# A change to a kernel

A Trainium2 kernel in Tile for eight cores. Each change is traced through the code before it is run; then its result is given, and at the end why.

## The inputs

From the reference program:

~~~python
kernel_name = 'mk_seq_preln_d1_jaxref_r8_403096'
~~~

The reference program's inputs, by name, type and shape, before any split over the cores:

~~~text
L0_attn_inputs: bfloat16 [8, 1024, 128]
L0_attn_ln_gamma: bfloat16 [128]
L0_attn_ln_beta: bfloat16 [128]
L0_attn_Wq: bfloat16 [16, 16]
L0_attn_bq: bfloat16 [16]
L0_attn_Wk: bfloat16 [16, 16]
L0_attn_bk: bfloat16 [16]
L0_attn_Wv: bfloat16 [16, 16]
L0_attn_bv: bfloat16 [16]
L0_attn_Wp: bfloat16 [16, 16]
L0_attn_u_bias: bfloat16 [8, 16]
L0_attn_v_bias: bfloat16 [8, 16]
L0_attn_Wo: bfloat16 [128, 128]
L0_attn_bo: bfloat16 [128]
L0_ffn_Wr1: bfloat16 [128, 64]
L0_ffn_br1: bfloat16 [64]
L0_ffn_ln_scale: bfloat16 [64]
L0_ffn_ln_bias: bfloat16 [64]
L0_ffn_Wr2: bfloat16 [64, 8]
L0_ffn_br2: bfloat16 [8]
L0_ffn_W1: bfloat16 [8, 128, 1024]
L0_ffn_b1: bfloat16 [8, 1024]
L0_ffn_W2: bfloat16 [8, 512, 128]
L0_ffn_b2: bfloat16 [8, 128]
~~~

## The kernel

This version passes the check below. Parts that the changes do not touch are left out, as marked.

~~~python
import math
import numpy as np
import concourse.bass as bass
import concourse.tile as tile
from concourse import mybir
BF = mybir.dt.bfloat16
F32 = mybir.dt.float32
AF = mybir.ActivationFunctionType
OP = mybir.AluOpType
AX = mybir.AxisListType
S, E, H, DH, NT = 1024, 128, 8, 16, 8
NEX, FF = 8, 512
ISC = 1.0 / math.sqrt(128.0)
NPRE = 0
BOUND2 = 64.0 * 75.0 * 75.0
def input_shard_spec():
    return {"L0_attn_inputs": (("core_a", "core_b", "hbm"), None, None)}
def _consts():
    import ml_dtypes
    bf = ml_dtypes.bfloat16
    p = np.arange(128)
    h, c = p // 16, p % 16
    ident = np.eye(128)
    bd = (h[:, None] == h[None, :]).astype(float)
    P0 = np.zeros((128, 2, 128))
    P1 = np.zeros((128, 2, 128))
    P2 = np.zeros((128, 2, 128))
    for i in range(128):
        g, hl = divmod(h[i], 4)
        P0[i, g, 32 * hl + c[i]] = 1
        P1[i, g, 32 * hl + 16 + c[i]] = 1
        if c[i] % 2 == 1:
            P2[i, g, 32 * hl + 16 + c[i] - 1] = -1
        else:
            P2[i, g, 32 * hl + 16 + c[i] + 1] = 1
    selE = np.zeros((128, 4))
    for r in range(128):
        if r % 32 < 16:
            selE[r, r // 32] = 1
    M = (p[:, None] > p[None, :]).astype(float)
    emask = np.ones((128, 64))
    emask[127, 56:64] = 0
    sel8 = np.zeros((128, 8))
    sel8[p, h] = 1
    rep = np.zeros((128, 128))
    rep[c, p] = 1
    small = np.concatenate(
        [ident, bd, rep, P1.reshape(128, 256), P2.reshape(128, 256),
         -P2.reshape(128, 256), P0.reshape(128, 256), M, selE, emask, sel8], axis=1)
    offs = {}
    o = 0
    for n, w in [("ident", 128), ("bd", 128), ("rep", 128), ("P1", 256), ("P2", 256), ("P2n", 256), ("P0", 256),
                 ("M", 128), ("selE", 4), ("emask", 64), ("sel8", 8)]:
        offs[n] = (o, w)
        o += w
    div = np.exp(np.arange(0, E, 2, dtype=np.float32) * np.float32(-math.log(10000.0) / E)).astype(np.float64)
    w = div[p // 2]
    n = np.arange(1026)
    C = np.cos(w[:, None] * n)
    Sn = np.sin(w[:, None] * n)
    PE = np.where((p % 2 == 0)[:, None], Sn, C)[:, :1024]
    trig = np.stack([C[:, 1023::-1], Sn[:, 1023::-1], C[:, 1:1025], Sn[:, 1:1025], PE])
    return small.astype(bf), offs, trig.astype(bf), ident.astype(np.float32)
def kernel(tc, ins, outs):
    nc = tc.nc
    out = outs[0][:, :, :]
    I = {k.replace("L0_attn_", "a_").replace("L0_ffn_", "f_"): v[(slice(None),) * len(v.shape)] for k, v in ins.items()}
    V, A, G, T, SY = nc.vector, nc.scalar, nc.gpsimd, nc.tensor, nc.sync
# ... lines 69 to 73 left out
    with ExitStack() as ctx:
        pool = ctx.enter_context(tc.sbuf_pool(name="pers", bufs=1))
        ps = ctx.enter_context(tc.psum_pool(name="ps", bufs=1))
        def sc(shape, dt=F32):
            return ps.tile(shape, dt, name="sc", tag="sc", bufs=3)
        def acc(shape, dt=F32):
            return ps.tile(shape, dt, name="acc", tag="acc", bufs=1)
        def cxt(shape, dt=F32):
            return ps.tile(shape, dt, name="cx", tag="cx", bufs=1)
        def t_(shape, dt, name):
            return pool.tile(shape, dt, name=name, tag=name)
        work = ctx.enter_context(tc.sbuf_pool(name="work", bufs=1))
        manual = ExitStack()
        manual.enter_context(tc.manual_schedule())
# ... lines 88 to 92 left out
        for hf in range(2):
# ... lines 94 to 101 left out
        A.activation(out=junk[:, 0:1], in_=eps[:, 1:2], func=AF.Sqrt)
# ... lines 103 to 108 left out
        trigs = [work.tile([128, 1024], BF, name="trig%d" % i, tag="gg", bufs=4) for i in range(4)] + [t_([128, 1024], BF, "trig4")]
# ... lines 110 to 112 left out
        for i in (4, 0, 1):
            SY.dma_start(out=trigs[i][:], in_=trig_d[i])
        def con(n):
            o, w = offs[n]
            return cs[:, o:o + w]
# ... lines 118 to 121 left out
        big = pool.tile([128, 16384], BF, name="w1r", tag="big", bufs=1)
# ... lines 123 to 145 left out
        SY.dma_start(out=w2[:], in_=I["f_W2"].rearrange("e (c f) d -> f e c d", f=128))
        ident = con("ident")
        bd3 = con("bd").rearrange("p (h d) -> p h d", h=8)
        st0 = t_([128, NT, 6], F32, "st0")
        mv0 = t_([128, NT, 2], F32, "mv0")
        r0 = t_([128, NT], F32, "r0")
        z = work.tile([128, 2048], BF, name="zq", tag="gT", bufs=3)[:, 0:1024].rearrange("p (t e) -> p t e", t=NT)
        xnT = t_([128, 1032], BF, "xnT")
# ... lines 154 to 159 left out
        wqp = t_([128, 128], BF, "wqp")
        a = t_([128, 1032], BF, "a")
        tCA, tSA, tCB, tSB = [work.tile([128, 1032], BF, name=n, tag=n, bufs=1) for n in ("tCA", "tSA", "tCB", "tSB")]
        QA = t_([128, 2, 1024], BF, "QA")
        QB = t_([128, 2, 1024], BF, "QB")
        K = t_([128, 2, 1032], BF, "K")
        pbias = t_([128, 2, 2], F32, "pbias")
        Vt = t_([128, NT, 8, 32], BF, "Vt")
        Vs = t_([128, NT, 8, 16], BF, "Vs")
        G.memset(wpad[:], 0.0)
        G.memset(xnT[:, 1024:1032], 0.0)
        G.memset(a[:, 1024:1032], 0.0)
        G.memset(tCB[:, 1024:1032], 0.0)
        G.memset(tSB[:, 1024:1032], 0.0)
        G.memset(K[:, :, 1024:1032], 0.0)
        G.memset(Vt[:, 0:3], 0.0)
        def ln_stats(src, t0, t1, st, mv):
            for t in range(t0, t1):
                V.bn_stats(out=st[:, t, :], in_=src[:, t, :])
            for t in range(t0, t1):
                V.bn_aggr(out=mv[:, t, :], in_=st[:, t, :])
        wr_ps = acc([128, 64])
        T.matmul(wr_ps[:], lhsT=con("rep")[0:16, :], rhs=ws[:].rearrange("p w d -> p (w d)"), start=True, stop=True)
        rw_ps = sc([128, 6], BF)
        T.transpose(rw_ps[:], rows[:], ident[0:6, 0:6])
        def sqrt_r0(hf):
            ts = slice(4 * hf, 4 * hf + 4)
            A.activation(out=r0[:, ts], in_=mv0[:, ts, 1], func=AF.Sqrt, scale=1.0 + 1e-5, bias=eps[:, 0:1])
        def scale_z(hf):
            ts = slice(4 * hf, 4 * hf + 4)
            V.reciprocal(out=r0[:, ts], in_=r0[:, ts])
            for t in range(4 * hf, 4 * hf + 4):
                V.tensor_scalar(out=z[:, t], in0=x_sb[:, t], scalar1=mv0[:, t, 0:1], scalar2=r0[:, t:t + 1], op0=OP.subtract, op1=OP.mult)
        def trans_z(hf):
            zp = sc([128, 4, 128], BF)
            for t in range(4):
                T.transpose(zp[:, t], z[:, 4 * hf + t], ident)
            A.activation(out=xnT[:, 512 * hf:512 * hf + 512].rearrange("e (p t) -> e t p", t=4), in_=zp[:], func=AF.Identity,
                         scale=colf[:, 0:1], bias=colf[:, 1:2])
        ln_stats(x_sb, 0, 4, st0, mv0)
        sqrt_r0(0)
        ln_stats(x_sb, 4, 8, st0, mv0)
        A.activation(out=wrep[:], in_=wr_ps[:].rearrange("p (w d) -> p w d", w=4), func=AF.Copy)
        sqrt_r0(1)
        for dst, i in ((wbd[:, 3], 3), (wbd[:, 0], 0), (wpad[:, 0, :, 0:16], 0), (wpad[:, 1, :, 0:16], 1), (wbd[:, 2], 2)):
            G.tensor_tensor(out=dst, in0=bd3, in1=wrep[:, i, :].unsqueeze(1).broadcast_to([128, 8, 16]), op=OP.mult)
        G.memset(Vt[:, 3:8], 0.0)
        G.memset(Vt[:, :, :, 16:17], 1.0)
        scale_z(0)
        V.tensor_copy(out=colf[:, 0:6], in_=rw_ps[:])
        V.tensor_tensor(out=colb[:, 2:3], in0=colf[:, 4:5], in1=colf[:, 3:4], op=OP.add)
        V.tensor_tensor(out=colb[:, 0:1], in0=colf[:, 4:5], in1=colf[:, 2:3], op=OP.add)
        V.tensor_copy(out=colb[:, 1:2], in_=colf[:, 5:6])
        wT_ps = sc([128, 2, 128], BF)
        for i in range(2):
            T.transpose(wT_ps[:, i], wbd[:, 3 - 3 * i].rearrange("p h d -> p (h d)"), ident)
        A.activation(out=wT[:], in_=wT_ps[:], func=AF.Copy)
        trans_z(0)
        wqp_ps = acc([128, 129])
        T.matmul(wqp_ps[:, 0:128], lhsT=wT[:, 1], rhs=wT[:, 0], start=True, stop=True, skip_group_check=True)
        T.matmul(wqp_ps[:, 128:129], lhsT=wT[:, 0], rhs=colb[:, 2:3], start=False, stop=True, skip_group_check=True)
        scale_z(1)
        V.tensor_copy(out=wqp[:], in_=wqp_ps[:, 0:128])
        V.tensor_copy(out=colf[:, 7:8], in_=wqp_ps[:, 128:129])
        trans_z(1)
        H2 = [slice(0, 512), slice(512, 1024)]
        def P(n, g):
            return con(n)[:, 128 * g:128 * g + 128]
        def wg(i, g):
            return wpad[:, i, 4 * g:4 * g + 4].rearrange("p h d -> p (h d)")
        def projA(hf):
            ap_ = sc([128, 512])
            T.matmul(ap_[:], lhsT=wqp[:], rhs=xnT[:, H2[hf]], start=True, stop=True)
            A.activation(out=a[:, H2[hf]], in_=ap_[:], func=AF.Identity, bias=colf[:, 7:8])
        def mulB(sl):
            V.tensor_tensor(out=tCB[:, sl], in0=a[:, sl], in1=trigs[2][:, sl], op=OP.mult)
            V.tensor_tensor(out=tSB[:, sl], in0=a[:, sl], in1=trigs[3][:, sl], op=OP.mult)
        def mulA(hf):
            sl = H2[hf]
            G.tensor_tensor(out=tCA[:, sl], in0=a[:, sl], in1=trigs[0][:, sl], op=OP.mult)
            G.tensor_tensor(out=tSA[:, sl], in0=a[:, sl], in1=trigs[1][:, sl], op=OP.mult)
        def projK(g, hf, al=acc):
            sl = H2[hf]
            kp = al([128, 512])
            T.matmul(kp[:], lhsT=wg(1, g), rhs=xnT[:, sl], start=True, stop=False)
            T.matmul(kp[:], lhsT=P("P1", g), rhs=trigs[4][:, sl], start=False, stop=True)
            V.tensor_scalar(out=K[:, g, sl], in0=kp[:], scalar1=pbias[:, g, 1:2], scalar2=None, op0=OP.add)
        def projQ(g, A_, hf, al=acc):
            sl = H2[hf]
            qp = al([128, 512])
            rs = sl if A_ else slice(512 * hf + 1, 512 * hf + 513)
            T.matmul(qp[:], lhsT=wg(0, g), rhs=xnT[:, sl], start=True, stop=False)
            T.matmul(qp[:], lhsT=P("P1", g), rhs=(tCA if A_ else tCB)[:, rs], start=False, stop=False)
            T.matmul(qp[:], lhsT=P("P2" if A_ else "P2n", g), rhs=(tSA if A_ else tSB)[:, rs], start=False, stop=True)
            dst = (QA if A_ else QB)[:, g, sl]
            if al is acc:
                V.tensor_scalar(out=dst, in0=qp[:], scalar1=pbias[:, g, 0:1], scalar2=None, op0=OP.add)
            else:
                A.activation(out=dst, in_=qp[:], func=AF.Identity, bias=pbias[:, g, 0:1])
        projA(0)
        projA(1)
        A.activation(out=junk[:, 1:2], in_=a[:, 1023:1024], func=AF.Exp)
        mulA(0)
        pb_ps = acc([128, 2, 2])
        for g in range(2):
            T.matmul(pb_ps[:, g, :], lhsT=P("P0", g), rhs=colb[:, 0:2], start=(g == 0), stop=True, skip_group_check=True)
        mulB(H2[0])
        V.tensor_copy(out=pbias[:], in_=pb_ps[:])
        mulB(slice(512, 520))
        projK(0, 1, sc)
        projQ(0, False, 0, sc)
        projK(0, 0)
        mulA(1)
        wv = wbd[:, 2].rearrange("p h d -> p (h d)")
        bv4 = bvb[:].unsqueeze(1).broadcast_to([128, 32, 16])
        def projV(s, hfs=(0, 1)):
            for hf in hfs:
                vp = acc([128, 4, 128])
                for t in range(4):
                    if s == 0:
                        cl = xnT[:, 512 * hf + 128 * t:512 * hf + 128 * t + 128]
                    else:
                        cl = xnT[:, 512 * hf + t + 1:512 * hf + t + 510:4]
                    T.matmul(vp[:, t], lhsT=cl, rhs=wv, start=(t == 0), stop=True, skip_group_check=True)
                dst = Vt[:, 4 * hf:4 * hf + 4, :, 0:16] if s == 0 else Vs[:, 4 * hf:4 * hf + 4]
                V.tensor_tensor(out=dst.rearrange("p t h d -> p (t h) d"), in0=vp[:].rearrange("p t (h d) -> p (t h) d", h=8), in1=bv4, op=OP.add)
        prod = t_([128, 2, 1024], BF, "prod")
        Es = t_([128, NT, 8], F32, "Es")
        xbo = t_([128, NT, 128], F32, "xbo")
        x2 = t_([128, NT, 128], F32, "x2")
        Mi = t_([128, 128], mybir.dt.int16, "Mi")
        Mb = Mi[:].unsqueeze(1).broadcast_to([128, 8, 128])
        sdp = {}
        def sd_prod(g):
            V.tensor_tensor(out=prod[:, g], in0=QA[:, g], in1=K[:, g, 1:1025], op=OP.mult)
        def sd_mm():
            ep = acc([128, NT, 8])
            sdp[0] = ep
            for t in range(NT):
                o = 512 * (t // 4) + t % 4
                for g in range(2):
                    T.matmul(ep[:, t, 4 * g:4 * g + 4], lhsT=prod[:, g, o:o + 509:4], rhs=con("selE"), start=(t == 0 and g == 0), stop=True, skip_group_check=True)
            A.activation(out=Es[:], in_=ep[:], func=AF.Exp, scale=ISC)
        def sd_mask():
            V.tensor_tensor(out=Es[:], in0=Es[:], in1=con("emask").rearrange("p (t h) -> p t h", t=NT), op=OP.mult)
        sqt = {}
        sqs = {}
        nrm = t_([128, 4], F32, "nrm")
        nr1 = t_([1, 4], F32, "nr1")
        flag = t_([1, 1], mybir.dt.int32, "flag")
        def bound_sq(i):
            src = [a[:, 0:1024], QA[:, 0], QA[:, 1], K[:, 0, 0:1024], K[:, 1, 0:1024]][i]
            if i // 2 not in sqt:
                sqt[i // 2] = work.tile([128, 2048], BF, name="sq", tag="gT", bufs=3)
            sqs[i] = sqt[i // 2][:, 1024 * (i % 2):1024 * (i % 2) + 1024]
            V.tensor_tensor(out=sqs[i], in0=src, in1=src, op=OP.mult)
        bps = {}
        def bound_mm():
            bp = acc([128, 3, 8, 8])
            for t in range(NT):
                for i in range(5):
                    o = ((i + 1) // 2, 4 * ((i + 1) % 2)) if i else (0, 0)
                    w = 4 if i else 8
                    T.matmul(bp[:, o[0], t, o[1]:o[1] + w], lhsT=sqs[i][:, 128 * t:128 * t + 128], rhs=con("selE") if i else con("sel8"),
                             start=(t == 0 and i == 0), stop=True, skip_group_check=True)
            V.tensor_reduce(out=nrm[:, 0:3], in_=bp[:].rearrange("p i t h -> p i (t h)"), op=OP.max, axis=AX.X)
        def bound_fin():
            np_ = acc([1, 3, 128])
            for i in range(3):
                T.transpose(np_[:, i], nrm[:, i:i + 1], id32[:])
            V.tensor_reduce(out=nr1[:, 0:3], in_=np_[:], op=OP.max, axis=AX.X)
            V.tensor_tensor(out=nr1[:, 1:2], in0=nr1[:, 1:2], in1=nr1[:, 2:3], op=OP.mult)
            V.scalar_tensor_tensor(out=nr1[:, 3:4], in0=nr1[:, 0:1], scalar=8.0, in1=nr1[:, 1:2], op0=OP.mult, op1=OP.add)
            V.tensor_scalar(out=flag[:], in0=nr1[:, 3:4], scalar1=BOUND2, scalar2=None, op0=OP.is_le)
        w1p = t_([128, NEX, 2 * FF], BF, "w1p")
        def prep_w1(e, j):
            sl_ = slice(512 * j, 512 * j + 512)
            G.tensor_tensor(out=w1p[:, e, sl_], in0=w1[:, e, sl_], in1=w1c[:, e, sl_], op=OP.subtract)
            if j == 1:
                SY.dma_start(out=w1p[0:1, e], in_=I["f_b1"][e:e + 1, :])
        def segs_of(qf, kt):
            d = kt - 4 * qf
            if 0 <= d < 4:
                sg = []
                if d > 0:
                    sg.append((QB, 0, 0, 128 * d))
                if d < 3:
                    sg.append((QA, 128 * d, 128 * (d + 1), 512 - 128 * (d + 1)))
                return sg, 384
            return [(QA if d < 0 else QB, 0, 0, 512)], 512
        pts = {}
        def score_mm(qf, g, kt, prs):
            q0 = 512 * qf
            segs, n = segs_of(qf, kt)
            sps = {pr: sc([128, 2, 512]) for pr in prs}
            for si, (Qx, po, qo, w) in enumerate(segs):
                for pr in prs:
                    for j in range(2):
                        rr = slice(64 * pr + 32 * j, 64 * pr + 32 * j + 32)
                        T.matmul(sps[pr][:, j, po:po + w], lhsT=K[rr, g, 128 * kt:128 * kt + 128], rhs=Qx[rr, g, q0 + qo:q0 + qo + w],
                                 start=(si == 0), stop=True, skip_group_check=True)
            return sps
        def score_exp(qf, g, kt, pr, sp):
            n = segs_of(qf, kt)[1]
            pt_ = work.tile([128, 1032], BF, name="pt", tag="pt", bufs=8)
            pt = pt_[:, 0:1024].rearrange("p (j q) -> p j q", j=2)
            A.activation(out=pt[:, :, 0:n], in_=sp[:, :, 0:n], func=AF.Exp, scale=ISC)
            qc = 128 * kt - 1 - 512 * qf
            if 0 <= qc < 512:
                G.memset(pt[0:1, :, qc:qc + 1], 0.0)
            pts[qf, g, kt, 2 * pr] = pt[:, 0]
            pts[qf, g, kt, 2 * pr + 1] = pt[:, 1]
        def diag_mm(qf, g, pr, Qx):
            sx = sc([128, 2, 512])
            for t in range(4):
                for j in range(2):
                    rr = slice(64 * pr + 32 * j, 64 * pr + 32 * j + 32)
                    tt = slice(512 * qf + 128 * t, 512 * qf + 128 * t + 128)
                    T.matmul(sx[:, j, 128 * t:128 * t + 128], lhsT=K[rr, g, tt], rhs=Qx[rr, g, tt], start=(t == 0), stop=True, skip_group_check=True)
            return sx
        def diag_sel(sa_, sb_):
            V.copy_predicated(out=sa_[:].rearrange("p j (t q) -> p (j t) q", t=4), mask=Mb, data=sb_[:].rearrange("p j (t q) -> p (j t) q", t=4))
        def diag_exp(qf, g, pr, sa_):
            pt = work.tile([128, 8, 128], BF, name="ptd", tag="ptd", bufs=4)
            A.activation(out=pt[:].rearrange("p a q -> p (a q)"), in_=sa_[:].rearrange("p j q -> p (j q)"), func=AF.Exp, scale=ISC)
            G.affine_select(out=pt[:], in_=pt[:], pattern=[[0, 8], [-1, 128]], compare_op=OP.not_equal, fill=0.0, base=-1, channel_multiplier=1)
            for j in range(2):
                pts[qf, g, "d", 2 * pr + j] = pt[:, 4 * j:4 * j + 4].rearrange("p t q -> p (t q)")
        cxs = {}
        cTs = {}
        def pv(qf, g, u, first, last):
            if first:
                cxs[qf, g] = cxt([128, 512])
            cx = cxs[qf, g]
            if u == "d":
                sgl = [(4 * qf + t, 128 * t, 128 * t, 128) for t in range(4)]
            else:
                sgl = [(u, po, qo, w) for (_, po, qo, w) in segs_of(qf, u)[0]]
            for si, (kt, po, qo, w) in enumerate(sgl):
                for hl in range(4):
                    T.matmul(cx[32 * hl:32 * hl + 32, qo:qo + w], lhsT=Vt[:, kt, 4 * g + hl, :], rhs=pts[qf, g, u, hl][:, po:po + w],
                             start=(first and si == 0), stop=last, skip_group_check=True)
            if last:
                if g == 0:
                    cTs[qf] = work.tile([128, 2, 512], BF, name="cT", tag="cT", bufs=2)
                V.tensor_copy(out=cTs[qf][:, g], in_=cx[:])
        def copy(hf, out, in_):
            if hf:
                A.activation(out=out, in_=in_, func=AF.Copy)
            else:
                V.tensor_copy(out=out, in_=in_)
        cnT = [t_([128, 4, 128], BF, "cnT%d" % i) for i in range(2)]
        evs = [t_([128, 4, 8, 16], F32, "ev%d" % i) for i in range(2)]
        def sd_ev(qf):
            ts = slice(4 * qf, 4 * qf + 4)
            ev = evs[qf]
            G.tensor_tensor(out=ev[:].rearrange("p t h d -> p (t h) d"), in0=Vs[:, ts].rearrange("p t h d -> p (t h) d"),
                            in1=Es[:, ts].rearrange("p t h -> p (t h)").unsqueeze(2).broadcast_to([128, 32, 16]), op=OP.mult)
        def post_a(qf):
            for _ in post_ag(qf):
                pass
        def post_ag(qf):
            cT = cTs[qf]
            ts = slice(4 * qf, 4 * qf + 4)
            ev = evs[qf]
            ctp = acc([128, 4, 8, 32], BF)
# ... lines 426 to 428 left out
            den = work.tile([128, 4, 8], F32, name="den", tag="den", bufs=2)
            V.tensor_tensor(out=den[:], in0=ctp[:, :, :, 16], in1=Es[:, ts], op=OP.add)
            V.reciprocal(out=den[:], in_=den[:])
            V.tensor_tensor(out=ev[:].rearrange("p t h d -> p (t h) d"), in0=ctp[:, :, :, 0:16].rearrange("p t h d -> p (t h) d"),
                            in1=ev[:].rearrange("p t h d -> p (t h) d"), op=OP.add)
            cn = work.tile([128, 4, 128], BF, name="cn", tag="cn", bufs=2)
            V.tensor_tensor(out=cn[:].rearrange("p t (h d) -> p (t h) d", h=8), in0=ev[:].rearrange("p t h d -> p (t h) d"),
                            in1=den[:].rearrange("p t h -> p (t h)").unsqueeze(2).broadcast_to([128, 32, 16]), op=OP.mult)
            yield
            cnp = acc([128, 4, 128], BF)
# ... lines 439 to 447 left out
        def late_prep():
            V.tensor_copy(out=wr1f[:], in_=wr1[:])
            V.memset(wr2[:], 0.0)
            for i in range(2):
                V.tensor_scalar(out=wr2[64 * i:64 * i + 64, i], in0=wr2b[64 * i:64 * i + 64, :], scalar1=0.5, scalar2=None, op0=OP.mult)
            V.tensor_scalar(out=wr2g[:], in0=wr2[:], scalar1=2.0, scalar2=None, op0=OP.mult)
            V.tensor_copy(out=lnc[:], in_=lncb[:])
        zT1 = [t_([128, 512], BF, "zT1_%d" % i) for i in range(2)]
        wTs = [t_([8, 512], BF, "wTs_%d" % i) for i in range(2)]
        wdr = [nc.dram_tensor("wdr%d" % i, [8, 512], BF) for i in range(2)]
        wbc = [t_([128, 8, 512], BF, "wbc%d" % i) for i in range(2)]
        def rt(n, shape, dt=F32):
            return work.tile(shape, dt, name=n, tag=n, bufs=1)
        def rsqrt4(dst, src, e):
            V.tensor_scalar(out=dst, in0=src, scalar1=e, scalar2=None, op0=OP.add)
            G.tensor_tensor(out=dst, in0=dst, in1=mhalf[:, 0:4], op=OP.pow)
        def post_b(hf):
            ts = slice(4 * hf, 4 * hf + 4)
            op_ = acc([128, 4, 128])
            for t in range(4):
                T.matmul(op_[:, t], lhsT=cnT[hf][:, t], rhs=wo[:], start=(t == 0), stop=True, skip_group_check=True)
            V.tensor_tensor(out=x2[:, ts], in0=op_[:], in1=xbo[:, ts], op=OP.add)
        def router(hf):
            for _ in router_g(hf):
                pass
# ... lines 473 to 547 left out
        def gate(hf, e):
            z = work.tile([128, 512], BF, name="ze", tag="ze", bufs=3)
            G.tensor_tensor(out=z[:], in0=wbc[hf][:, e], in1=zT1[hf][:], op=OP.mult)
            ze[hf, e] = z
        hxt = pool.tile([128, 16384], BF, name="hx", tag="big", bufs=1)
        hx = hxt[:, 0:4096 * max(NPRE, 1)].rearrange("p (e j c q) -> p e j c q", e=max(NPRE, 1), j=2, c=4)
        def pre(e, j, c):
            if j == 0 and (0, e) not in ze:
                gate(0, e)
            xp = acc([128, 512])
            T.matmul(xp[:], lhsT=w1p[:, e, 512 * j + 128 * c:512 * j + 128 * c + 128], rhs=(zT1[0] if j else ze[0, e])[:], start=True, stop=True)
            V.tensor_copy(out=hx[:, e, j, c], in_=xp[:])
        def keep_busy(w=512):
            dp = acc([128, 512])
            T.matmul(dp[:, 0:w], lhsT=ident, rhs=cs[:, 0:w], start=True, stop=True)
        ys = {}
        def second(hf, e, gT, cs_):
            yp = ys[hf]
            for t in range(4):
                for c in cs_:
                    T.matmul(yp[:, t], lhsT=gT[:, c, 128 * t:128 * t + 128], rhs=w2[:, e, c], start=False, stop=(e == NEX - 1 and c == 3), skip_group_check=True)
        def begin(hf):
            ys[hf] = cxt([128, 4, 128])
            for t in range(4):
                T.matmul(ys[hf][:, t], lhsT=wTs[hf][:, 128 * t:128 * t + 128], rhs=b2s[:], start=(t == 0), stop=False, skip_group_check=True)
        def gtile():
            return work.tile([128, 2048], BF, name="gT", tag="gT", bufs=3)[:].rearrange("p (c q) -> p c q", c=4)
        def expert_pre(e):
            gT = gtile()
            for cc in range(2):
                gg = work.tile([128, 1024], BF, name="gg", tag="gg", bufs=4)[:].rearrange("p (c q) -> p c q", c=2)
                A.activation(out=gg, in_=hx[:, e, 1, 2 * cc:2 * cc + 2], func=AF.Gelu_apprx_tanh)
                V.tensor_tensor(out=gT[:, 2 * cc:2 * cc + 2], in0=gg, in1=hx[:, e, 0, 2 * cc:2 * cc + 2], op=OP.mult)
            second(0, e, gT, range(4))
        def expert(hf, e, mid):
# ... lines 583 to 585 left out
            for cc in range(2):
# ... lines 587 to 592 left out
                gg = work.tile([128, 1024], BF, name="gg", tag="gg", bufs=4)[:].rearrange("p (c q) -> p c q", c=2)
                A.activation(out=gg, in_=xg[:], func=AF.Gelu_apprx_tanh)
                xl = sc([128, 2, 512])
                for j in range(2):
                    c = 2 * cc + j
                    T.matmul(xl[:, j], lhsT=w1p[:, e, 128 * c:128 * c + 128], rhs=ze[hf, e][:], start=True, stop=True)
                V.tensor_tensor(out=gT[:, 2 * cc:2 * cc + 2], in0=xl[:], in1=gg, op=OP.mult)
            return gT
        mine = t_([128, NT * 128], BF, "mine")
        every = [hxt[:, 8192:12288].rearrange("p (r f) -> p r f", r=8)] * 2
        def finish(hf):
            sl = slice(512 * hf, 512 * hf + 512)
            V.tensor_tensor(out=mine[:, sl].rearrange("p (t e) -> p t e", t=4), in0=ys[hf][:], in1=x2[:, 4 * hf:4 * hf + 4], op=OP.add)
            with tc.collective(replica_groups=[list(range(8))], shared_outs=[every[hf]], sems=1) as cc:
                (recv,) = cc.sems
                cc.remote_dma_broadcast_einops(every[hf], mine[:, sl], remote_sem=recv, repeat="R p f -> S p R f")
                cc.wait_inc(recv, 16, acquire=[every[hf]])
            SY.dma_start(out=out.rearrange("r (h p t) e -> h p r (t e)", h=2, p=128)[hf], in_=every[hf])
        units = []
        for qf in range(2):
            for g in range(2):
                kts = [4, 5, 6, 7, 0, 1, 2, 3] if qf == 0 else [0, 1, 2, 3, 4, 5, 6, 7]
                for i, kt in enumerate(kts):
                    units.append((qf, g, kt, i))
        if True:
            w1l = [(prep_w1, (i // 2, i % 2)) for i in range(16)]
            def xbo_():
                G.tensor_tensor(out=xbo[:], in0=x_sb[:], in1=bob[:].unsqueeze(1).broadcast_to([128, NT, 128]), op=OP.add)
            def mi_():
                V.tensor_copy(out=Mi[:], in_=con("M"))
            half0 = {0: (projQ, (0, True, 0)), 1: (projV, (0, (1,))), 2: (projV, (0, (0,))), 3: (projK, (1, 1)), 4: (projQ, (1, False, 0)), 5: (projK, (1, 0)),
                     6: (projQ, (1, True, 0)), 7: (projQ, (0, True, 1)), 8: (projQ, (1, True, 1)), 9: (projQ, (0, False, 1)), 10: (projQ, (1, False, 1)),
                     11: (projV, (1, (0,))), 12: (projV, (1, (1,))), 13: (sd_mm, ()), 14: (bound_mm, ()), 16: (bound_fin, ())}
            dve0 = {0: (mi_, ()), 1: (mulB, (slice(520, 1024),)), 2: (xbo_, ()), 3: (bound_sq, (0,)), 6: (bound_sq, (3,)), 7: (sd_prod, (0,)), 8: (bound_sq, (1,)),
                    9: (bound_sq, (4,)), 10: (sd_prod, (1,)), 11: (bound_sq, (2,)), 12: (late_prep, ()), 14: (sd_mask, ()), 15: (sd_ev, (0,)), 20: (sd_ev, (1,))}
            pre_l = [(e, 1, c) for e in range(NPRE) for c in range(4)] + [(e, 0, c) for e in range(NPRE) for c in range(4)]
            def stage0():
                yield from post_ag(0)
                yield
                post_b(0)
                yield from router_g(0)
            chain = None
            zready = wready = False
            steps = 0
            pend = []
            for n, (qf, g, kt, i) in enumerate(units):
                if i not in (2, 5):
                    sps = score_mm(qf, g, kt, (0, 1))
                    for pr in range(2):
                        score_exp(qf, g, kt, pr, sps[pr])
                else:
                    pr = i // 4
                    sp0 = score_mm(qf, g, kt, (0,))[0]
                    score_exp(qf, g, kt, 0, sp0)
                    sa_ = diag_mm(qf, g, pr, QA)
                    diag_sel(sa_, sb_)
                    sp1 = score_mm(qf, g, kt, (1,))[1]
                    score_exp(qf, g, kt, 1, sp1)
                    diag_exp(qf, g, pr, sa_)
                while len(pend) > 1:
                    pv(*pend.pop(0))
                pend.append((qf, g, kt, i == 0, False))
                if i == 7:
                    pend.insert(len(pend) - 1, (qf, g, "d", False, False))
                    pend[-1] = (qf, g, kt, False, True)
                if n == 18:
                    chain = stage0()
                if chain is not None and next(chain, "end") == "end":
                    chain = None
                    wready = True
                if 4 <= n and w1l:
                    f, args = w1l.pop(0)
                    f(*args)
                for d in (half0, dve0):
                    if n in d:
                        f, args = d.pop(n)
                        f(*args)
                if n >= 23:
                    for _ in range(-(-len(pre_l) // (32 - n))):
                        if pre_l and (pre_l[0][1] == 1 or wready):
                            pre(*pre_l.pop(0))
                if i in (1, 4):
                    sb_ = diag_mm(qf, g, i // 3, QB)
            while pend:
                pv(*pend.pop(0))
            for a_ in pre_l:
                pre(*a_)
            if chain is not None:
                for _ in chain:
                    pass
            assert not half0 and not dve0 and not w1l
        manual.close()
        rv = nc.values_load(flag[0:1, 0:1], min_val=0, max_val=1)
        with tc.If(rv < 1, label="rowmax"):
            MM = hxt[:, 0:2048].bitcast(mybir.dt.int16)
            DD = hxt[:, 2048:4096].bitcast(mybir.dt.int16)
            G.memset(MM, 1)
            G.memset(DD, 0)
            G.affine_select(out=MM, in_=MM, pattern=[[1, 2048]], compare_op=OP.is_gt, fill=0, base=-1024, channel_multiplier=-1)
            G.affine_select(out=DD, in_=DD, pattern=[[1, 2048]], compare_op=OP.not_equal, fill=1, base=-1025, channel_multiplier=-1)
            cnn = hxt[:, 4096:4352].rearrange("p (h d) -> p h d", h=8)
            G.memset(cnn, 0.0)
            G.memset(cnn[:, :, 16:17], 1.0)
            G.memset(Es[:], 0.0)
            for qt in range(NT):
                qs = slice(128 * qt, 128 * qt + 128)
                ms = slice(1024 - 128 * qt, 2048 - 128 * qt)
                cc8 = work.tile([128, 8], F32, name="cc8", tag="cc8", bufs=2)
                cp = acc([128, 8])
                for g in range(2):
                    T.matmul(cp[:, 4 * g:4 * g + 4], lhsT=prod[:, g, qs], rhs=con("selE"), start=(g == 0), stop=True, skip_group_check=True)
                V.tensor_copy(out=cc8[:], in_=cp[:])
                for h in range(H):
                    g, hl = divmod(h, 4)
                    rr = slice(32 * hl, 32 * hl + 32)
                    sA, sB = sc([128, 1024]), sc([128, 1024])
# ... lines 709 to 711 left out
                    sS = work.tile([128, 2048], BF, name="sS", tag="gT", bufs=3)[:].bitcast(F32)
# ... lines 713 to 715 left out
                    mx = work.tile([128, 2], F32, name="mx", tag="mx", bufs=2)
                    V.tensor_reduce(out=mx[:, 0:1], in_=sS, op=OP.max, axis=AX.X)
                    V.tensor_scalar(out=mx[:, 0:1], in0=mx[:, 0:1], scalar1=-ISC, scalar2=None, op0=OP.mult)
                    pb = hxt[:, 5120:6144]
                    A.activation(out=pb, in_=sS, func=AF.Exp, scale=ISC, bias=mx[:, 0:1], accum_out=mx[:, 1:2])
                    V.reciprocal(out=mx[:, 1:2], in_=mx[:, 1:2])
                    pp = acc([128, 8, 128], BF)
                    for kt in range(8):
                        T.transpose(pp[:, kt], pb[:, 128 * kt:128 * kt + 128], ident)
                    pT = hxt[:, 6144:7168].rearrange("p (k q) -> p k q", k=8)
                    V.tensor_copy(out=pT, in_=pp[:])
                    co = acc([128, 16])
                    for kt in range(8):
                        T.matmul(co[:], lhsT=pT[:, kt], rhs=Vt[:, kt, h, 0:16], start=(kt == 0), stop=(kt == 7))
                    V.tensor_scalar(out=cnn[:, h, 0:16], in0=co[:], scalar1=mx[:, 1:2], scalar2=None, op0=OP.mult)
                cp2 = acc([128, 2, 128], BF)
                for g in range(2):
# ... lines 733 to 739 left out
            for e in range(NPRE):
                ze.pop((0, e))
                for r in range(8):
                    pre(e, r // 4, r % 4)
        A.activation(out=junk[0:1, 3:4], in_=cTs[1][0:1, 0, 0:1], func=AF.Gelu_apprx_tanh)
        def stage1():
            yield from post_ag(1)
            yield
            post_b(1)
            yield from router_g(1)
        chain = stage1()
        begin(0)
        for e in range(NPRE):
            expert_pre(e)
            for _ in range(3):
                next(chain, None)
        prev = None
        todo = [(0, e) for e in range(NPRE, NEX)] + [(1, e) for e in range(NEX)]
        for hf, e in todo:
            if hf == 1 and e == 0:
# ... lines 760 to 762 left out
            def mid():
                if hf == 0:
                    with tc.high_priority():
                        for _ in range(4):
                            next(chain, None)
                if nxt and nxt[0][0] == hf:
                    gate(*nxt[0])
            gT = expert(hf, e, mid)
            if prev is not None:
                second(*prev, range(4))
                if prev[1] == NEX - 1:
# ... lines 774 to 779 left out
~~~

## The check

Each version is built for the chip and then run in the instruction-level simulator with its race detector on. The run must end, and the outputs must be finite and agree with the reference within bounds. A version can fail by a data race, a semaphore race, a deadlock, NaN or inf, wrong values, a read of memory that it has not written, or a refusal by the build. The simulator fills memory that was never written with NaN and refuses most reads of bytes that still belong to an earlier tile. Tile gives a tile its slot at its first write; tiles of one tag take their slots in the order in which the code first writes them, while other ready work may be reordered; a deadlock over slots is found when the kernel is built. The race detector takes semaphore waits and drains, with what follows from them, as order. Queue order serves between TensorE's matmuls and transposes, except in the row-tile case below; on another engine it does not order a compute instruction's write after an earlier compute instruction's read, whatever the distance. It also counts as data races, when nothing orders them, two engines on one PSUM bank and 32-partition quadrant, reads included; two matmuls from different row tiles of one tiling mode into one bank and quadrant; and two Pool instructions in which different Q7 cores both read or both write the same 16 partitions, the cores being counted from each operand's start partition. A wait on an engine's compute instruction covers its earlier compute instructions. Most reads of SBUF or PSUM bytes last written under another tensor's name are refused, padding included.

## Change 1, to the kernel above

~~~diff
--- before.py
+++ after.py
@@ -37,7 +37,6 @@
     for r in range(128):
         if r % 32 < 16:
             selE[r, r // 32] = 1
-    M = (p[:, None] > p[None, :]).astype(float)
     emask = np.ones((128, 64))
     emask[127, 56:64] = 0
     sel8 = np.zeros((128, 8))
@@ -46,11 +45,11 @@
     rep[c, p] = 1
     small = np.concatenate(
         [ident, bd, rep, P1.reshape(128, 256), P2.reshape(128, 256),
-         -P2.reshape(128, 256), P0.reshape(128, 256), M, selE, emask, sel8], axis=1)
+         -P2.reshape(128, 256), P0.reshape(128, 256), selE, emask, sel8], axis=1)
     offs = {}
     o = 0
     for n, w in [("ident", 128), ("bd", 128), ("rep", 128), ("P1", 256), ("P2", 256), ("P2n", 256), ("P0", 256),
-                 ("M", 128), ("selE", 4), ("emask", 64), ("sel8", 8)]:
+                 ("selE", 4), ("emask", 64), ("sel8", 8)]:
         offs[n] = (o, w)
         o += w
     div = np.exp(np.arange(0, E, 2, dtype=np.float32) * np.float32(-math.log(10000.0) / E)).astype(np.float64)
@@ -287,8 +286,6 @@
         Es = t_([128, NT, 8], F32, "Es")
         xbo = t_([128, NT, 128], F32, "xbo")
         x2 = t_([128, NT, 128], F32, "x2")
-        Mi = t_([128, 128], mybir.dt.int16, "Mi")
-        Mb = Mi[:].unsqueeze(1).broadcast_to([128, 8, 128])
         sdp = {}
         def sd_prod(g):
             V.tensor_tensor(out=prod[:, g], in0=QA[:, g], in1=K[:, g, 1:1025], op=OP.mult)
@@ -339,52 +336,58 @@
                 SY.dma_start(out=w1p[0:1, e], in_=I["f_b1"][e:e + 1, :])
         def segs_of(qf, kt):
             d = kt - 4 * qf
-            if 0 <= d < 4:
-                sg = []
-                if d > 0:
-                    sg.append((QB, 0, 0, 128 * d))
-                if d < 3:
-                    sg.append((QA, 128 * d, 128 * (d + 1), 512 - 128 * (d + 1)))
-                return sg, 384
-            return [(QA if d < 0 else QB, 0, 0, 512)], 512
+            if d < 0:
+                return [(0, 128, QA, 0, 512)]
+            if d > 3:
+                return [(0, 128, QB, 0, 512)]
+            b = 128 * d
+            sg = [(0, 64, QB, 0, b)] if d else []
+            return sg + [(64, 64, QB, 0, b + 64), (0, 64, QA, b, 512 - b), (64, 64, QA, b + 64, 448 - b)]
         pts = {}
-        def score_mm(qf, g, kt, prs):
+        def score_mm(qf, g, kt):
             q0 = 512 * qf
-            segs, n = segs_of(qf, kt)
-            sps = {pr: sc([128, 2, 512]) for pr in prs}
-            for si, (Qx, po, qo, w) in enumerate(segs):
-                for pr in prs:
+            sps = {pr: sc([128, 2, 512]) for pr in range(2)}
+            seen = set()
+            for k0, kn, Qx, qo, w in segs_of(qf, kt):
+                for pr in range(2):
                     for j in range(2):
                         rr = slice(64 * pr + 32 * j, 64 * pr + 32 * j + 32)
-                        T.matmul(sps[pr][:, j, po:po + w], lhsT=K[rr, g, 128 * kt:128 * kt + 128], rhs=Qx[rr, g, q0 + qo:q0 + qo + w],
-                                 start=(si == 0), stop=True, skip_group_check=True)
+                        T.matmul(sps[pr][k0:k0 + kn, j, qo:qo + w], lhsT=K[rr, g, 128 * kt + k0:128 * kt + k0 + kn], rhs=Qx[rr, g, q0 + qo:q0 + qo + w],
+                                 start=k0 not in seen, stop=True, skip_group_check=True)
+                seen.add(k0)
             return sps
         def score_exp(qf, g, kt, pr, sp):
-            n = segs_of(qf, kt)[1]
             pt_ = work.tile([128, 1032], BF, name="pt", tag="pt", bufs=8)
             pt = pt_[:, 0:1024].rearrange("p (j q) -> p j q", j=2)
-            A.activation(out=pt[:, :, 0:n], in_=sp[:, :, 0:n], func=AF.Exp, scale=ISC)
-            qc = 128 * kt - 1 - 512 * qf
+            A.activation(out=pt, in_=sp[:], func=AF.Exp, scale=ISC)
+            d = kt - 4 * qf
+            qc = 128 * d - 1
             if 0 <= qc < 512:
                 G.memset(pt[0:1, :, qc:qc + 1], 0.0)
+            if 0 <= d < 4:
+                for h_ in range(2):
+                    bl = pt[64 * h_:64 * h_ + 64, :, 128 * d + 64 * h_:128 * d + 64 * h_ + 64]
+                    G.affine_select(out=bl, in_=bl, pattern=[[0, 2], [1, 64]], compare_op=OP.is_ge, fill=0.0, base=0, channel_multiplier=-1)
+                G.memset(pt[64:65, :, 128 * d + 63:128 * d + 64], 0.0)
             pts[qf, g, kt, 2 * pr] = pt[:, 0]
             pts[qf, g, kt, 2 * pr + 1] = pt[:, 1]
-        def diag_mm(qf, g, pr, Qx):
+        def diag_mm(qf, g, pr):
             sx = sc([128, 2, 512])
             for t in range(4):
-                for j in range(2):
-                    rr = slice(64 * pr + 32 * j, 64 * pr + 32 * j + 32)
-                    tt = slice(512 * qf + 128 * t, 512 * qf + 128 * t + 128)
-                    T.matmul(sx[:, j, 128 * t:128 * t + 128], lhsT=K[rr, g, tt], rhs=Qx[rr, g, tt], start=(t == 0), stop=True, skip_group_check=True)
+                for h_ in range(2):
+                    for j in range(2):
+                        rr = slice(64 * pr + 32 * j, 64 * pr + 32 * j + 32)
+                        o = 512 * qf + 128 * t + 64 * h_
+                        T.matmul(sx[64 * h_:64 * h_ + 64, j, 64 * t:64 * t + 64], lhsT=K[rr, g, o:o + 64], rhs=QB[rr, g, o:o + 64], start=(t == 0), stop=True, skip_group_check=True)
             return sx
-        def diag_sel(sa_, sb_):
-            V.copy_predicated(out=sa_[:].rearrange("p j (t q) -> p (j t) q", t=4), mask=Mb, data=sb_[:].rearrange("p j (t q) -> p (j t) q", t=4))
-        def diag_exp(qf, g, pr, sa_):
-            pt = work.tile([128, 8, 128], BF, name="ptd", tag="ptd", bufs=4)
-            A.activation(out=pt[:].rearrange("p a q -> p (a q)"), in_=sa_[:].rearrange("p j q -> p (j q)"), func=AF.Exp, scale=ISC)
-            G.affine_select(out=pt[:], in_=pt[:], pattern=[[0, 8], [-1, 128]], compare_op=OP.not_equal, fill=0.0, base=-1, channel_multiplier=1)
+        def diag_exp(qf, g, pr, sx):
+            pt = work.tile([128, 2, 256], BF, name="ptd", tag="ptd", bufs=4)
+            A.activation(out=pt[:], in_=sx[:, :, 0:256], func=AF.Exp, scale=ISC)
+            for h_ in range(2):
+                bl = pt[64 * h_:64 * h_ + 64].rearrange("p j (t q) -> p (j t) q", t=4)
+                G.affine_select(out=bl, in_=bl, pattern=[[0, 8], [-1, 64]], compare_op=OP.is_ge, fill=0.0, base=-2, channel_multiplier=1)
             for j in range(2):
-                pts[qf, g, "d", 2 * pr + j] = pt[:, 4 * j:4 * j + 4].rearrange("p t q -> p (t q)")
+                pts[qf, g, "d", 2 * pr + j] = pt[:, j]
         cxs = {}
         cTs = {}
         def pv(qf, g, u, first, last):
@@ -392,12 +395,12 @@
                 cxs[qf, g] = cxt([128, 512])
             cx = cxs[qf, g]
             if u == "d":
-                sgl = [(4 * qf + t, 128 * t, 128 * t, 128) for t in range(4)]
+                sgl = [(64 * h_, 64, 4 * qf + t, 64 * t, 128 * t + 64 * h_, 64) for t in range(4) for h_ in range(2)]
             else:
-                sgl = [(u, po, qo, w) for (_, po, qo, w) in segs_of(qf, u)[0]]
-            for si, (kt, po, qo, w) in enumerate(sgl):
+                sgl = [(0, 128, u, 0, 0, 512)]
+            for si, (k0, kn, kt, po, qo, w) in enumerate(sgl):
                 for hl in range(4):
-                    T.matmul(cx[32 * hl:32 * hl + 32, qo:qo + w], lhsT=Vt[:, kt, 4 * g + hl, :], rhs=pts[qf, g, u, hl][:, po:po + w],
+                    T.matmul(cx[32 * hl:32 * hl + 32, qo:qo + w], lhsT=Vt[k0:k0 + kn, kt, 4 * g + hl, :], rhs=pts[qf, g, u, hl][k0:k0 + kn, po:po + w],
                              start=(first and si == 0), stop=last, skip_group_check=True)
             if last:
                 if g == 0:
@@ -618,12 +621,10 @@
             w1l = [(prep_w1, (i // 2, i % 2)) for i in range(16)]
             def xbo_():
                 G.tensor_tensor(out=xbo[:], in0=x_sb[:], in1=bob[:].unsqueeze(1).broadcast_to([128, NT, 128]), op=OP.add)
-            def mi_():
-                V.tensor_copy(out=Mi[:], in_=con("M"))
             half0 = {0: (projQ, (0, True, 0)), 1: (projV, (0, (1,))), 2: (projV, (0, (0,))), 3: (projK, (1, 1)), 4: (projQ, (1, False, 0)), 5: (projK, (1, 0)),
                      6: (projQ, (1, True, 0)), 7: (projQ, (0, True, 1)), 8: (projQ, (1, True, 1)), 9: (projQ, (0, False, 1)), 10: (projQ, (1, False, 1)),
                      11: (projV, (1, (0,))), 12: (projV, (1, (1,))), 13: (sd_mm, ()), 14: (bound_mm, ()), 16: (bound_fin, ())}
-            dve0 = {0: (mi_, ()), 1: (mulB, (slice(520, 1024),)), 2: (xbo_, ()), 3: (bound_sq, (0,)), 6: (bound_sq, (3,)), 7: (sd_prod, (0,)), 8: (bound_sq, (1,)),
+            dve0 = {1: (mulB, (slice(520, 1024),)), 2: (xbo_, ()), 3: (bound_sq, (0,)), 6: (bound_sq, (3,)), 7: (sd_prod, (0,)), 8: (bound_sq, (1,)),
                     9: (bound_sq, (4,)), 10: (sd_prod, (1,)), 11: (bound_sq, (2,)), 12: (late_prep, ()), 14: (sd_mask, ()), 15: (sd_ev, (0,)), 20: (sd_ev, (1,))}
             pre_l = [(e, 1, c) for e in range(NPRE) for c in range(4)] + [(e, 0, c) for e in range(NPRE) for c in range(4)]
             def stage0():
@@ -636,19 +637,11 @@
             steps = 0
             pend = []
             for n, (qf, g, kt, i) in enumerate(units):
-                if i not in (2, 5):
-                    sps = score_mm(qf, g, kt, (0, 1))
-                    for pr in range(2):
-                        score_exp(qf, g, kt, pr, sps[pr])
-                else:
-                    pr = i // 4
-                    sp0 = score_mm(qf, g, kt, (0,))[0]
-                    score_exp(qf, g, kt, 0, sp0)
-                    sa_ = diag_mm(qf, g, pr, QA)
-                    diag_sel(sa_, sb_)
-                    sp1 = score_mm(qf, g, kt, (1,))[1]
-                    score_exp(qf, g, kt, 1, sp1)
-                    diag_exp(qf, g, pr, sa_)
+                sps = score_mm(qf, g, kt)
+                for pr in range(2):
+                    score_exp(qf, g, kt, pr, sps[pr])
+                if i in (2, 5):
+                    diag_exp(qf, g, i // 4, diag_mm(qf, g, i // 4))
                 while len(pend) > 1:
                     pv(*pend.pop(0))
                 pend.append((qf, g, kt, i == 0, False))
@@ -671,8 +664,6 @@
                     for _ in range(-(-len(pre_l) // (32 - n))):
                         if pre_l and (pre_l[0][1] == 1 or wready):
                             pre(*pre_l.pop(0))
-                if i in (1, 4):
-                    sb_ = diag_mm(qf, g, i // 3, QB)
             while pend:
                 pv(*pend.pop(0))
             for a_ in pre_l:
~~~

### Trace

1. The hunks, in order.
   - Constants: `M` leaves `small` and `offs`; later columns move down by 128.
   - `Mi` and `Mb` go (SBUF int16 tile, tag "Mi").
   - `segs_of` now returns key ranges `(k0, kn, Qx, qo, w)`.
   - `score_mm` always makes both `sc` tiles and writes key halves.
   - `score_exp` exponentiates all 512 columns per head, then adds two `G.affine_select` calls and a memset on row 64.
   - `diag_mm` computes only 64x64 QB blocks; `diag_sel` goes; `diag_exp` uses a [128, 2, 256] `ptd` tile.
   - `pv` contracts 64 keys at a time for "d", and 128 otherwise.
   - `mi_` and its `dve0` entry go; the unit loop loses the branch that kept `sb_`.

2. Constants. Are the offsets still consistent? Both the concatenation and the width list lose `M` (128) at the same position, between P0 and selE. `con` uses `offs`, so selE, emask and sel8 follow. The largest fixed slice printed, `cs[:, 0:w]` with w = 512, is inside the 1,356 remaining columns (128·3 + 256·4 − 128 is not the sum; see the next step). The allocation of `cs` is in a left-out line.

3. Correction of that sum: ident, bd and rep give 384, four P blocks give 1,024, selE 4, emask 64 and sel8 8, so 1,484. 512 still fits. The only printed user of `con("M")` was `mi_`, which is removed too. `dve0` without key 0 is harmless, since the loop tests `if n in d`, and the final assert still sees an empty dictionary.

4. `segs_of` coverage: does the full-width Exp read unwritten PSUM? For d = 0 the list is (64,64,QB,0,64), (0,64,QA,0,512), (64,64,QA,64,448). Partitions 0..63 get columns 0..511; partitions 64..127 get 0..63 and 64..511. For d = 2, b = 256: lower half QB 0..255 and QA 256..511; upper half QB 0..319 and QA 320..511. For d = 3, b = 384: upper half QB 0..447 and QA 448..511, width 448 − 384 = 64. Every column is written on every partition, so the read is covered.

5. Accumulate flags in `score_mm`. `start=k0 not in seen` is true for the first write of each half. For d = 1 the order is k0 = 0 start, k0 = 64 start, then two without start. The Trainium skill's PSUM page says the clear covers the bank on the quadrants written. The halves are quadrants 0-1 and 2-3, so neither clears the other. Later writes go to fresh columns with clear bits and overwrite. The `seen.add` comes after the four (pr, j) writes, each in its own bank, so all four banks start properly.

6. Row tiles in `score_mm` and `diag_mm`. Rows are 64·pr + 32·j, and the output is `sps[pr][..., j, ...]`. A [128, 2, 512] fp32 tile is two banks, j choosing the bank. Each bank therefore takes one row tile only. `diag_mm` has a fixed pr and bank j, so again one row tile per bank. The reuse of an `sc` slot by another row tile waits for the ScalarE reader of the old tile. No row-tile conflict here.

7. Values of the mask. Key k uses QA when k <= q and QB when k > q, with k = q+1 zeroed. Main tile: both 64x64 diagonal blocks hold QA scores, and `is_ge` on q − k keeps k <= q. The off-diagonal block k >= 64, q < 64 holds QB; its one k = q+1 element is row 64, column 63, which `G.memset(pt[64:65, :, 128 * d + 63:...])` zeroes. The "d" tile keeps k − q − 2 >= 0, hence k >= q+2. The sum covers each pair once. `diag_exp` reads columns 0..255, all written by four t blocks on both halves. The mathematics agrees.

8. Pool instructions. Could different Q7 cores write the same 16 partitions? Counted from the start partition, the select on 64..127 and the memset on row 64 both give core 0 partitions 64..79. The select on 0..63 and the memset on row 0 both start at 0. Columns 128d+63 and 128d+64 onward are disjoint. Pool touches SBUF only. These agree.

9. Slots. Per unit `sc` needs two tiles, plus one in units i = 2 and 5, from three slots; each is released by its Exp, and no `sb_` is held across units any more. `ptd` has 4 slots, halved in size. PSUM stays at 6 + 1 + 1 banks. No cycle appears.

10. `pv`, the "d" case. Trace (0, 0, "d"): `sgl` is (0,64,kt 0,0,0,64), (64,64,kt 0,0,64,64), (0,64,kt 1,64,128,64) and so on, eight entries. For each, hl runs 0..3 with
    `T.matmul(cx[32 * hl:32 * hl + 32, qo:qo + w], lhsT=Vt[k0:k0 + kn, ...], rhs=...[k0:k0 + kn, ...]`.
    Entry 0, hl = 0: row tile 0..63, output partitions 0..31, columns 0..63. Entry 1, hl = 0: row tile 64..127, output partitions 0..31, columns 64..127. `cx` is one [128, 512] fp32 tile, exactly one bank. So two row tiles of one mode (64 rows by 32 columns) write the same bank and the same quadrant.

11. Does anything order these two? Only three matmuls, hl = 1..3, lie between them in the emitted order, and they use other quadrants of row tile 0..63. No reader sits between, and the next `cx` reader is the `V.tensor_copy` at `last`. Both are TensorE instructions, so Tile gives queue order only. The TensorE page says matmuls on distinct row groups run concurrently, with starts about 4 ns apart. The PSUM page says two writes from different row tiles of one mode into one bank and quadrant raise a collision, or give silently wrong sums for narrow writes. Disjoint columns do not help, since the unit is bank and quadrant.

12. Could legality stop it earlier? Starts 0 and 64 and output starts 0, 32, 64, 96 are aligned positions; 64-row tiles and 32-column tiles are both multiples of the 32x32 sub-array. The Trainium skill states no ban on the 64-by-32 pairing, though it does not list it either. The former code had K = 128 in this place, so the row-tile question did not arise there. The ordinary entries `(0, 128, u, 0, 0, 512)` remain full-row. `expert`, `post_ag` and `router_g` are partly left out and do not touch this.

13. Weighing. Masks, coverage, flags and slots hold. The one fault is in `pv` for "d": row tiles 0 and 64 follow each other into one `cx` bank and quadrant, eight entries per call, in all four (qf, g) groups, with no semaphore between. It is present on every schedule. A build refusal of the 64-by-32 shape is a lesser possibility. The forecast is a data race in PSUM.

Verdict before the run: it fails with a data race (chance of passing: 6 in 100).

### Result

The version failed with a data race.

~~~text
concourse.bass_interp.WorkerRaceCondition: Worker process crashed during simulation: 1 (exit code 1), 2 (exit code 1), 3 (exit code 1), 4 (exit code 1), 5 (exit code 1), 6 (exit code 1), 7 (exit code 1), 8 (exit code 1)
Worker 1 raised bass_rust.PsumBankConflict: PSUM bank conflict (core 0): PE WRITE(cx_384) and the earlier PE WRITE(cx_384) both use PSUM bank 7, partitions 0-31, and nothing orders them: the earlier instruction is PE instruction #380 and engine PE is only synchronized with PE instructions through #344. PSUM collision: two Tensor Engine matmuls from different row tiles (stationary operands at SBUF partitions 0 and 64, tiling mode 64x32) write the same PSUM bank quadrant (partitions 0-31 and 0-31) without ordering. The PE array runs different row tiles of one tiling mode concurrently; on trn2 th [cut]
Prior Instruction I-611 :  PE Matmult out=[dt.float32@cx_384_set:[[512, 32], [1, 64]]] in=[dt.bfloat16@ptd_380_set:[[512, 64], [1, 64]], dt.bfloat16@Vt_186_set:[[2048, 64], [1, 32]]] start_tensor_calc=False stop_tensor_calc=False tile_size=(64, 32) tile_position=(0, 0) ldweights=False  layer=timed_kernel
Current Instruction I-615 :  PE Matmult out=[dt.float32@cx_384_set+64:[[512, 32], [1, 64]]] in=[dt.bfloat16@ptd_380_set+32768:[[512, 64], [1, 64]], dt.bfloat16@Vt_186_set+131072:[[2048, 64], [1, 32]]] start_tensor_calc=False stop_tensor_calc=False tile_size=(64, 32) tile_position=(64, 0) ldweights=False  layer=timed_kernel
Prior Instruction Traceback:
File "kernel.py", line 646, in kernel
pv(*pend.pop(0))
File "kernel.py", line 403, in pv
T.matmul(cx[32 * hl:32 * hl + 32, qo:qo + w], lhsT=Vt[k0:k0 + kn, kt, 4 * g + hl, :], rhs=pts[qf, g, u, hl][k0:k0 + kn, po:po + w],
~~~

## Trying a fix

Step 10 found this. I-611 and I-615 are entries 0 and 1 of `sgl`, hl = 0: row tiles 0 and 64, mode 64x32, `cx_384`, bank 7, partitions 0-31. Contracting all 128 keys over a zero-padded "d" tile leaves one row tile. The message is cut.

~~~diff
--- before.py
+++ after.py
@@ -379,14 +379,17 @@
                         rr = slice(64 * pr + 32 * j, 64 * pr + 32 * j + 32)
                         o = 512 * qf + 128 * t + 64 * h_
-                        T.matmul(sx[64 * h_:64 * h_ + 64, j, 64 * t:64 * t + 64], lhsT=K[rr, g, o:o + 64], rhs=QB[rr, g, o:o + 64], start=(t == 0), stop=True, skip_group_check=True)
+                        c_ = 128 * t + 64 * h_
+                        T.matmul(sx[64 * h_:64 * h_ + 64, j, c_:c_ + 64], lhsT=K[rr, g, o:o + 64], rhs=QB[rr, g, o:o + 64], start=(t == 0), stop=True, skip_group_check=True)
             return sx
         def diag_exp(qf, g, pr, sx):
-            pt = work.tile([128, 2, 256], BF, name="ptd", tag="ptd", bufs=4)
-            A.activation(out=pt[:], in_=sx[:, :, 0:256], func=AF.Exp, scale=ISC)
+            pt = work.tile([128, 8, 128], BF, name="ptd", tag="ptd", bufs=4)
+            sv = sx[:].rearrange("p j (t q) -> p (j t) q", t=4)
             for h_ in range(2):
-                bl = pt[64 * h_:64 * h_ + 64].rearrange("p j (t q) -> p (j t) q", t=4)
+                V.memset(pt[64 * h_:64 * h_ + 64, :, 64 - 64 * h_:128 - 64 * h_], 0.0)
+                bl = pt[64 * h_:64 * h_ + 64, :, 64 * h_:64 * h_ + 64]
+                A.activation(out=bl, in_=sv[64 * h_:64 * h_ + 64, :, 64 * h_:64 * h_ + 64], func=AF.Exp, scale=ISC)
                 G.affine_select(out=bl, in_=bl, pattern=[[0, 8], [-1, 64]], compare_op=OP.is_ge, fill=0.0, base=-2, channel_multiplier=1)
             for j in range(2):
-                pts[qf, g, "d", 2 * pr + j] = pt[:, j]
+                pts[qf, g, "d", 2 * pr + j] = pt[:, 4 * j:4 * j + 4].rearrange("p t q -> p (t q)")
         cxs = {}
         cTs = {}
@@ -396,5 +399,5 @@
             cx = cxs[qf, g]
             if u == "d":
-                sgl = [(64 * h_, 64, 4 * qf + t, 64 * t, 128 * t + 64 * h_, 64) for t in range(4) for h_ in range(2)]
+                sgl = [(0, 128, 4 * qf + t, 128 * t, 128 * t, 128) for t in range(4)]
             else:
                 sgl = [(0, 128, u, 0, 0, 512)]
~~~

Every `pv` matmul now contracts 128 rows, so `cx` sees one row tile. The score work stays at 64x64 QB blocks; the other two blocks of each "d" square are zero and add nothing. `ptd` returns to 2,048 bytes per slot, as before the change. New are two Vector memsets and a second Exp on disjoint bytes. The main risk is an older fault hidden so far, such as the selects on partitions 64 to 127. Chance of passing: 80 in 100.

The patched version passed the check.

The run confirms the padded "d" tile: one row tile writes `cx`, and the patch cures the fault on every schedule. It passed in the simulator only; it was not run on a chip. The patch gives up the change's halved `ptd` tile, its single Exp and its 64-key contraction in `pv`, and keeps the 64x64 score blocks. In `pv`, `k0` and `kn` are now always 0 and 128. The changed lines were tested only together.

## Why change 1 failed

The rule is the PSUM page's: two TensorE writes from different row tiles of one tiling mode may not share a PSUM bank and 32-partition quadrant unless something orders them. Queue order does not serve here. Before the change `pv` contracted all 128 keys in every matmul, so there was one row tile and the question did not arise.

The fault can show on a chip too: the PSUM page gives error 1004 for such writes at 4 or more fp32 columns, and these have 64. This kernel on a chip: not run.

The trace in hindsight. The forecast was right. Steps 10 and 11 decided it and hold.

Step 2's "1,356 remaining columns" is false; 384 + 1,024 + 4 + 64 + 8 gives 1,484, which step 3 itself put right.

Step 12's doubt over the 64-by-32 pairing is settled: the message prints tile_size=(64, 32), so the build took it.

The patched version leaves the main tile's masks, coverage and flags of steps 4 to 8 as they were, and moves the "d" blocks to columns 128t + 64h_.

To carry over. When matmuls contract fewer than 128 partitions, list for each PSUM bank and 32-partition quadrant the stationary operand's start partitions; two different starts in one tiling mode with nothing ordering them can collide, even on disjoint columns.
